# A change to a kernel

A Trainium2 kernel in raw Bass. Each change is traced through the code before it is run; then its result is given, and at the end why.

## The inputs

From the reference program:

~~~python
kernel_name = 'mk_adaln_attn_ffn_d2_seqx_r4_9a46e1'
~~~

The reference program's inputs, by name, type and shape:

~~~text
x: float32 [8, 512, 256]
cond_512: float32 [8, 128]
itok_BxS_0_999: int32 [8, 512]
itok_BxS_0_4: int32 [8, 512]
cond_64: float32 [8, 64]
fside_Bx32_0: float32 [8, 32]
mask_BxS_ik0: int32 [8, 512]
L0_cond_k_aff_w: float32 [256, 128]
L0_cond_k_aff_b: float32 [256]
L0_cond_k_w: float32 [256, 256]
L0_cond_k_b: float32 [256]
L0_cond_o_aff_w: float32 [256, 128]
L0_cond_o_aff_b: float32 [256]
L0_cond_o_w: float32 [256, 256]
L0_cond_o_b: float32 [256]
L0_attn_w_qkv: float32 [768, 256]
L0_attn_b_qkv: float32 [768]
L0_attn_w1_write: float32 [64, 256]
L0_attn_w2_write: float32 [64, 256]
L0_attn_w1_read: float32 [64, 256]
L0_attn_w2_read: float32 [64, 256]
L0_attn_w_out: float32 [256, 256]
L0_attn_b_out: float32 [256]
L0_attn_decay_logits: float32 [16]
L0_attn_bias_scale: float32 [16]
L0_cond2_pw_g: float32 [250, 256]
L0_cond2_pw_b: float32 [250, 256]
L0_cond2_cp_g: float32 [5, 256]
L0_cond2_cp_b: float32 [5, 256]
L0_cond2_tm_g: float32 [5, 256]
L0_cond2_tm_b: float32 [5, 256]
L0_cond2_ms_g: float32 [3, 256]
L0_cond2_ms_b: float32 [3, 256]
L0_cond2_mem_W1: float32 [128, 256]
L0_cond2_mem_b1: float32 [256]
L0_cond2_mem_W2: float32 [256, 256]
L0_cond2_mem_b2: float32 [256]
L0_cond2_mem_g: float32 [256]
L0_cond2_mem_be: float32 [256]
L0_cond2_noi_W1: float32 [64, 256]
L0_cond2_noi_b1: float32 [256]
L0_cond2_noi_W2: float32 [256, 256]
L0_cond2_noi_b2: float32 [256]
L0_cond2_noi_g: float32 [256]
L0_cond2_noi_be: float32 [256]
L0_cond2_res_W1: float32 [32, 256]
L0_cond2_res_b1: float32 [256]
L0_cond2_res_W2: float32 [256, 256]
L0_cond2_res_b2: float32 [256]
L0_cond2_res_g: float32 [256]
L0_cond2_res_be: float32 [256]
L0_cond2_int_W1: float32 [1536, 256]
L0_cond2_int_b1: float32 [256]
L0_cond2_int_W2: float32 [256, 256]
L0_cond2_int_b2: float32 [256]
L0_cond2_int_g: float32 [256]
L0_cond2_int_be: float32 [256]
L0_cond2_aw: float32 [6]
L0_ffn_Wr: float32 [256, 8]
L0_ffn_br: float32 [8]
L0_ffn_W1: float32 [8, 256, 1024]
L0_ffn_b1: float32 [8, 1024]
L0_ffn_W2: float32 [8, 1024, 256]
L0_ffn_b2: float32 [8, 256]
L1_cond_down_project: float32 [256, 64]
L1_cond_down_gamma: float32 [128, 64]
L1_cond_down_beta: float32 [128, 64]
L1_cond_up_project: float32 [64, 256]
L1_cond_up_gamma: float32 [128, 256]
L1_cond_up_beta: float32 [128, 256]
L1_attn_Wq: float32 [256, 256]
L1_attn_bq: float32 [256]
L1_attn_Wk: float32 [256, 256]
L1_attn_bk: float32 [256]
L1_attn_Wv: float32 [256, 256]
L1_attn_bv: float32 [256]
L1_attn_Wo: float32 [256, 256]
L1_attn_bo: float32 [256]
L1_attn_orf: float32 [64, 16]
L1_cond2_W_dec: float32 [128, 7710]
L1_cond2_b_dec: float32 [7710]
L1_cond2_V: float32 [30, 256]
L1_ffn_weight_q: int8 [256, 256]
L1_ffn_weight_scale: float32 [256]
L1_ffn_bias: float32 [256]
~~~

## The kernel

This version passes the check below. Parts that the changes do not touch are left out, as marked.

~~~python
from contextlib import ExitStack
import numpy as np
import concourse.bass as bass
from concourse import mybir
F32 = mybir.dt.float32
BF16 = mybir.dt.bfloat16
I32 = mybir.dt.int32
I8 = mybir.dt.int8
U32 = mybir.dt.uint32
ALU = mybir.AluOpType
ACT = mybir.ActivationFunctionType
X = mybir.AxisListType.X
P = 128
B, S, D = 8, 512, 256
T = S // P
K2 = D // P
H, DH = 16, 16
HG = 4
# ... lines 19 to 23 left out
M = 64
# ... lines 25 to 29 left out
KR = 30
# ... lines 31 to 49 left out
def spread(ap, at, n, step=0):
    dims = [list(d) for d in ap.ap]
    dims.insert(at, [step, n])
    return bass.AP(ap.tensor, ap.offset, dims)
def program(nc, a, out, scratch_kind="Internal", parts="ABC"):
# ... lines 55 to 60 left out
    prow_d = nc.dram_tensor("prow_d", [B, 2 * D + 2 * M + 2 * D], F32, kind=scratch_kind).ap()
# ... lines 62 to 65 left out
    with top:
        def sb_in(ctx, name, shape, dt=F32):
            return ctx.enter_context(nc.sbuf_tensor(name, shape, dt))
        bank = [top.enter_context(nc.psum_tensor(f"bank{i}", [P, 512], F32)) for i in range(8)]
        ident = sb_in(top, "ident", [P, P])
        pcol = sb_in(top, "pcol", [P, B, 8])
        eps_ln = sb_in(top, "eps_ln", [P, 2])
# ... lines 73 to 84 left out
            def done(ins):
                n[0] += 1
                ins.then_inc(sem, 1)
                return n[0]
            def settle():
                eng.wait_ge(sem, n[0])
            return done, settle
        if True:
            l0 = ExitStack()
            with l0:
                sb = lambda name, shape, dt=F32: sb_in(l0, name, shape, dt)
                kow = sb("kow", [P, 2, K2, D])
# ... lines 97 to 103 left out
                obcol = sb("obcol", [P, 3 * K2 + 1])
                gcol, becol = obcol[:, K2:2 * K2], obcol[:, 2 * K2:3 * K2]
# ... lines 106 to 113 left out
                facw = sb("facw", [P, H])
                fack = sb("fack", [P, HG, 5])
# ... lines 116 to 121 stand in the diff
                    cond = sbt("cond", [P, 3, B])
                    affw = sbt("affw", [P, 2, K2, P])
# ... lines 124 to 128 left out
                    ib1 = sbt("ib1", [P, K2])
# ... lines 130 to 140 left out
                    drow = sbt("drow", [B, D])
                    dco = sbt("dco", [P, K2, B])
# ... lines 143 to 147 left out
                    mmv = sbt("mmv", [B, 3, 4])
                    dgu = sbt("dgu", [P, 2 * M + 2 * D])
                    dguo = sbt("dguo", [B, 2 * M + 2 * D])
                    wdc = sbt("wdc", [P, KR, D + 1])
                    bdc = sbt("bdc", [P, K2, KR])
                    bdl = sbt("bdl", [KR, 1])
                    vv = sbt("vv", [KR, D])
                    uu = sbt("uu", [P, K2, B, KR])
# ... lines 156 to 168 stand in the diff
                        with nc.Block() as block:
                            @block.sync
                            def _(sp):
                                for dst, name in ((cond, "cond"), (affw, "affw"), (affb, "affb"), (kow, "kow"),
# ... lines 173 to 178 stand in the diff
                                sp.dma_start(mrow[:], spread(a["mrow"], 0, B)).then_inc(s("load2"), 16)
                                for dst, name in ((dgu, "dgu"), (wdc, "wdc"), (bdc, "bdc"), (bdl, "bdl"), (vv, "vv")):
                                    sp.dma_start(dst[:], a[name]).then_inc(s("load3"), 16)
                                for dst, name in ((wvl, "wvl"), (wout, "wout"), (wint2, "wint2"), (wr, "wr"),
                                                  (obcol, "obcol"), (sel, "sel"), (tri, "tri"), (negb, "negb"), (identb, "identb"), (bvcol, "bvcol")):
                                    sp.dma_start(dst[:], a[name]).then_inc(s("load4"), 16)
# ... lines 185 to 205 stand in the diff
                                sp.wait_ge(s("load1"), 128)
                                sp.wait_ge(s("load2"), 128)
                                sp.wait_ge(s("load3"), 80)
                            @block.gpsimd
                            def _(pool):
                                pool.memset(zero[:], 0.0).then_inc(s("zero_ok"), 1)
# ... lines 212 to 217 stand in the diff
                                for w in range(2):
                                    for m in range(K2):
# ... lines 220 to 233 left out
                                for j, k in enumerate((P, 64, 32)):
                                    mm = pe.matmul(bank[3 + j][0:B, 0:D], cond[0:k, j, :], m1[0:k, j, :], start=True, stop=True)
                                    mm.then_inc(s("m1_mm"), 1)
# ... lines 237 to 242 stand in the diff
                                mm.then_inc(s("u_mm"), 1)
                                pe.wait_ge(s("g1_ok"), 1)
                                pe.wait_ge(s("u_ok"), 1)
                                for j in range(3):
                                    for m in range(K2):
                                        mm = pe.transpose(bank[6][:, (j * K2 + m) * B:(j * K2 + m + 1) * B],
# ... lines 249 to 254 stand in the diff
                                    mm.then_inc(s("ut_mm"), 1)
# ... lines 256 to 261 left out
                                pe.wait_ge(s("ut_ok"), NG)
                                pe.matmul(bank[7][0:B, 0:D], ul[:, :], vv[:, :], start=True, stop=True).then_inc(s("brow_mm"), 1)
                                for n in range(B * K2):
                                    if n >= 3:
                                        pe.wait_ge(s("wde_ok"), n - 2)
                                    pe.matmul(bank[n % 3][:, 0:D], ut[:, n // 4, (n % 4) * P:(n % 4 + 1) * P], vv[:, :], start=True, stop=True)\
                                        .then_inc(s("wde_mm"), 1)
# ... lines 269 to 283 left out
                                hw = M + D
# ... lines 285 to 288 left out
                                pe.wait_ge(s("bvw_ok"), 1)
# ... lines 290 to 295 stand in the diff
                                act.wait_ge(s("ones_ok"), 3)
                                act.wait_ge(s("load1"), 128)
                                act.activation(kow2[:], kow[:], ACT.Square).then_inc(s("sq_ok"), 1)
                                act.wait_ge(s("absx"), 1)
                                act.activation(tmp[:], tmp[:], ACT.Exp, scale=-1.0).then_inc(s("expx"), 1)
                                act.wait_ge(s("awsub"), 1)
                                done(act.activation(aws[:], aws[:], ACT.Exp, accum_out=awr[:, 0:1]))
                                settle()
                                act.activation(tmp2[:], tmp[:], ACT.Ln, bias=1.0).then_inc(s("lnx"), 1)
                                act.wait_ge(s("lnd_ok"), 1)
                                act.wait_ge(s("load2"), 128)
                                for h in range(H):
                                    act.activation(wdiag[:, h, :], posd[:], ACT.Exp, scale=lnd[:, h:h + 1])
                                act.activation(facr[:], lnd[:, 0:H], ACT.Exp, scale=cst[:, 0:1])
                                act.activation(facw[:], lnd[:, 0:H], ACT.Exp, scale=cst[:, 1:2])
                                for v in range(3):
                                    last = act.activation(fack[:, :, v], lnd[:, H:H + HG], ACT.Exp, scale=float(P * v))
                                last.then_inc(s("pow_ok"), 1)
                                act.wait_ge(s("dem_mm"), 2)
                                act.activation(drow[:], bank[1][0:B, 0:D], ACT.Sqrt, bias=eps_ln[0:B, 1:2])
                                act.activation(dco[:], bank[2][:, 0:K2 * B].rearrange("p (o b) -> p o b", b=B), ACT.Sqrt,
# ... lines 317 to 327 stand in the diff
                                dve.wait_ge(s("load1"), 128)
                                dve.tensor_scalar(tmp2[:], dlr[:], -1.0, None, ALU.mult).then_inc(s("neg"), 1)
                                done(dve.tensor_reduce(awr[:, 1:2], row("aw"), X, ALU.max))
# ... lines 331 to 333 left out
                                dve.tensor_scalar(aws[:], row("aw"), awr[:, 1:2], None, ALU.subtract).then_inc(s("awsub"), 1)
                                done(dve.tensor_scalar(lnd[:], dlr[:], 0.0, None, ALU.min))
                                dve.wait_ge(s("style_mm"), 1)
                                for w in range(2):
                                    for m in range(K2):
                                        n = w * K2 + m
                                        done(dve.tensor_scalar(pcol[:, :, n], bank[0][:, n * B:(n + 1) * B],
                                                               affb[:, w, m:m + 1], None, ALU.add))
                                settle()
                                sty = pcol[:, :, 0:4].rearrange("p b (w m) -> p w m b", w=2)
                                for w in range(2):
                                    last = dve.tensor_tensor(style2[:, w], sty[:, w], sty[:, w], ALU.mult)
                                last.then_inc(s("sq_ok"), 1)
                                dve.wait_ge(s("lnx"), 1)
# ... lines 348 to 356 stand in the diff
                                for j in range(2, 5):
# ... lines 358 to 374 left out
                                done(dve.tensor_tensor(facr[:], facr[:], row("bs"), ALU.mult))
# ... lines 376 to 378 left out
                                dve.wait_ge(s("m1_mm"), 3)
# ... lines 380 to 393 stand in the diff
                                settle()
# ... lines 395 to 397 left out
                                for j in range(3):
                                    last = dve.bn_aggr(mmv[:, j, 0:2], mstat[:, j, :])
# ... lines 400 to 455 stand in the diff
                dpad = att_buf[:, (NPR + 3) * S:(NPR + 3) * S + (T + 1) * P]
                qT = sb("qT", [P, HG, S])
# ... lines 458 to 465 left out
                lines = qT[:].rearrange("p g s -> p (g s)")[:, S:S + 2 * T * 2 * H * NOFF].rearrange("p (n t s c) -> p n t s c", n=2, t=T, c=NOFF)
# ... lines 467 to 495 left out
                units = [(2 * (2 * d + x) + c, i) for d in range(H // 4) for i in (3, 0, 2, 1) for c in range(2) for x in range(2)]
# ... lines 497 to 504 stand in the diff
                tiles_upto = lambda k: sum(JT[0:k])
                W1, W2, RT = K2 * HID, KH * D, 3
                ew1 = [v.rearrange("p (m h) -> p m h", m=K2) for v in (big[:, 0:W1], kkf[:, 0:W1])]
                ew2 = [v.rearrange("p (m f) -> p m f", m=KH) for v in (big[:, W1:W1 + W2], kkf[:, W1:W1 + W2])]
                eb1 = [big[:, W1 + W2 + KH * n:W1 + W2 + KH * n + KH] for n in range(2)]
# ... lines 510 to 523 left out
                def iteration(b1, b2, b3):
                    lctx = ExitStack()
                    with lctx:
# ... lines 527 to 542 left out
                        with nc.Block() as block:
                            @block.sync
# ... lines 545 to 551 stand in the diff
                                if b3 is not None:
                                    sp.dma_start(x1_d[b3], x1[:]).then_inc(s("x1_out"), 16)
                                def expert_loads():
                                    def store(k):
                                        e, lo, hi = JOBS[k]
                                        sp.wait_ge(s("e_y_ok"), tiles_upto(k + 1))
                                        sp.dma_start(y_e[e][:, lo:hi], yy[k % 2][:, 0:hi - lo]).then_inc(s(f"e_out{k % 2}"), 16)
# ... lines 559 to 599 left out
                            def _(pool):
# ... lines 601 to 608 left out
                                if b2 is not None:
                                    pool.memset(cT[:, :, 0:1], 0.0).then_inc(s("c0_ok"), 1)
                                    for t in range(T):
                                        last = pool.memset(vp[:, t, :, DH:2 * DH], 0.0)
                                    last.then_inc(s("gap_ok"), 1)
# ... lines 614 to 619 left out
                                def products(t):
                                    for n, (lo, hi) in enumerate(PARTS):
                                        if t:
                                            pool.wait_ge(s("sc_low"), 2 * (t - 1) + n + 1)
                                        pool.tensor_tensor(prod[:, lo:hi], spread(kx[:, t, 0:D], 1, hi - lo),
                                                           spread(kx[:, t, DH * lo:DH * lo + D], 1, hi - lo, DH), ALU.mult)\
                                            .then_inc(s("prod_ok"), 1)
# ... lines 627 to 651 left out
                                if b1 is not None:
# ... lines 653 to 656 left out
                                    pool.tensor_copy(sc[:, :, 1:8, H:2 * H], sc[:, :, 1:8, 0:H]).then_inc(s("sc_wide"), 1)
                                    pool.wait_ge(s("sc_wide"), 1)
                                    for d in range(1, 8):
                                        last = pool.tensor_copy(sc[:, :, H - d, 0:H], sc[:, :, d, H - d:2 * H - d])
                                    last.then_inc(s("sc_full"), 1)
                                    pool.wait_ge(s("ex_ok"), 1)
                                    for t in range(T):
                                        for c in range(2):
                                            if t:
                                                pool.wait_ge(s("pv_used"), 4 * (t - 1) + 2 * (c + 1))
                                            kv = kx[:, t, c * P:c * P + P].rearrange("p (h d) -> p h d", d=DH)
# ... lines 668 to 1001 left out
                            def _(act):
                                done, settle = chain_of(act, s("act_own"))
                                def token_stream():
# ... lines 1005 to 1018 left out
                                    for o in range(K2):
                                        yield AT["c_out"] + 2 * o
                                        act.wait_ge(s("c_mm"), o + 1)
                                        act.activation(cT[:, o, 1:S + 1], bank[SIDE[o]][:], ACT.Identity,
                                                       bias=obcol[:, o:o + 1], scale=pc1[:, 4 + o:5 + o])
                                def router_stream():
# ... lines 1025 to 1052 left out
                                    for m in range(K2):
                                        act.wait_ge(s("fT_mm"), m + 1)
                                        act.activation(hT[:, m, :], bank[SIDE[m]][:], ACT.Identity, bias=becol[:, m:m + 1],
                                                       scale=gcol[:, m:m + 1]).then_inc(s("fT_ok"), 1)
# ... lines 1057 to 1072 left out
                                def expert_stream():
                                    def relu(k, *os):
                                        n = JT[k] * P
                                        for o in os:
# ... lines 1077 to 1080 left out
                                            act.activation(hid[:, o, 0:n], bank[2 + o % 2][:, 0:n], ACT.Relu,
                                                           bias=eb1[k % 2][:, o:o + 1]).then_inc(s("e_h_ok"), 1)
# ... lines 1083 to 1100 left out
                                def turned(u):
# ... lines 1102 to 1105 left out
                                    act.copy(prT[:, u % 3, 0:n], bank[3 + u % 2][:, 0:n]).then_inc(s("prT_ok"), 1)
                                def raw_out(c):
                                    act.wait_ge(s("val_mm"), (c + 1) * N // 4)
                                    act.copy(aT2[:, c, :], bank[5][:]).then_inc(s("raw_ok"), 1)
                                def sums_out(c):
                                    act.wait_ge(s("rT_mm"), c + 1)
                                    act.copy(rT, bank[2][0:H // 2, :]).then_inc(s("rT_ok"), 1)
# ... lines 1113 to 1127 left out
                                if b2 is not None:
                                    act.wait_ge(s("line_mm"), 1)
                                    for c in range(2):
                                        both = bank[c][:].rearrange("p (t f) -> p t f", t=2)
                                        for dst, src in ((0, 0), (64, 192), (128, 64)):
                                            n = 128 if dst == 128 else 64
                                            act.copy(pts[:, 2 * c:2 * c + 2, dst:dst + n], both[:, :, src:src + n]).then_inc(s("line_ok"), 1)
                                    act.wait_ge(s("len2"), 1)
                                    act.activation(ln[:], ln[:], ACT.Sqrt).then_inc(s("len_ok"), 1)
# ... lines 1137 to 1143 left out
                                    act.copy(qT[:, 0, :], bank[0][:]).then_inc(s("q_ok"), 1)
# ... lines 1145 to 1154 left out
                            def _(dve):
                                done, settle = chain_of(dve, s("dve_own"))
                                def token_weights():
                                    done(dve.tensor_copy(pc1[:], pcol[:, b1, :]))
                                    settle()
                                    for m in range(K2):
                                        done(dve.tensor_scalar(wk[:, m, :], kow[:, 0, m, :], pc1[:, m:m + 1], None, ALU.mult))
# ... lines 1162 to 1168 stand in the diff
                                    for c in range(2):
                                        last = dve.tensor_tensor(kx[:, 2 * c:2 * c + 2, 0:D],
                                                                 bank[SIDE[c]][:].rearrange("p (t f) -> p t f", t=2),
                                                                 spread(row("kb"), 1, 2), ALU.add)
                                    last.then_inc(s("kx_half"), 1)
                                    for t in range(T):
                                        for n, (lo, hi) in enumerate(PARTS):
                                            yield AT["sums"][2 * t + n]
                                            dve.wait_ge(s("prod_ok"), 2 * t + n + 1)
                                            dve.tensor_reduce(sc[:, t, lo:hi, 0:H], prod[:, lo:hi].rearrange("p o (h d) -> p o h d", d=DH),
                                                              X, ALU.add).then_inc(s("sc_low"), 1)
                                    yield AT["full"]
                                    dve.wait_ge(s("sc_full"), 1)
# ... lines 1182 to 1185 left out
                                    for t in range(T):
                                        last = dve.tensor_tensor(ex[:, t], sc[:, t, :, 0:H], spread(mx[:, t, :], 1, H), ALU.subtract)
                                    last.then_inc(s("ex_in"), 1)
                                    yield AT["den"]
                                    dve.wait_ge(s("ex_ok"), 1)
# ... lines 1191 to 1194 left out
                                    for t in range(T):
                                        for c in range(4):
                                            yield AT["pv"][4 * t + c]
                                            dve.wait_ge(s("pv_ok"), 2 * t + c // 2 + 1)
                                            w = D // 4
                                            dve.tensor_reduce(nA1[:, t, c * w:(c + 1) * w], pv[:, c * w:(c + 1) * w, :],
                                                              X, ALU.add).then_inc(s("pv_used"), 1)
                                    yield AT["norm"]
                                    settle()
                                    dve.wait_ge(s("pv_used"), 4 * T)
                                    nv = nA1.rearrange("p t (h d) -> p (t h) d", d=DH)
                                    dve.tensor_tensor(nv, nv, spread(rs[:].rearrange("p t h -> p (t h)"), 2, DH), ALU.mult)\
                                        .then_inc(s("on_ok"), 1)
                                def moments(src, var):
# ... lines 1209 to 1211 left out
                                    for t in range(T):
                                        last = dve.bn_aggr(mv[:, t, 0:2], stat[:, t, :])
                                    last.then_inc(s(var), 1)
# ... lines 1215 to 1348 left out
                                def features():
# ... lines 1350 to 1383 left out
                                    for t in range(T):
                                        dve.wait_ge(s("qk_mm"), t + 1)
                                        last = dve.tensor_tensor(qk[:, 0, t, :, :, 0:DH], by_head(bank[QK_BANK[t]][:])[:, :, 0],
# ... lines 1387 to 1390 left out
                                    for t in range(T):
                                        for line in range(2):
                                            last = dve.tensor_tensor(qk[:, 1:HG, t, line, :, 0:DH], by_head(bank[QK_BANK[t]][:])[:, line, 1:HG],
                                                                     by_head(row("bqk"))[:, line, 1:HG], ALU.add)
                                    last.then_inc(s("qk_ok"), 1)
                                    advance(side, AT["h1"])
                                def feature_stream():
                                    for g in range(1, HG):
                                        yield AT["gq_out"][g]
                                        dve.wait_ge(s("qkT_mm"), 2 * g + 1)
                                        dve.tensor_copy(qT[:, g, :], bank[SIDE[0]][:]).then_inc(s("q_ok"), 1)
                                def invert(c):
                                    dve.wait_ge(s("exp_ok"), (c + 1) * N // 2)
                                    dve.reciprocal(rinv[:, :, 8 * c:8 * c + 8], rsum[:, :, 8 * c:8 * c + 8]).then_inc(s("rinv_ok"), 1)
# ... lines 1405 to 1453 left out
                                if b2 is not None:
# ... lines 1455 to 1460 left out
                                    for c in range(2):
                                        dve.wait_ge(s("out_mm"), c + 1)
                                        last = dve.tensor_tensor(x1[:, 2 * c:2 * c + 2, :], bank[c][:].rearrange("p (t f) -> p t f", t=2),
                                                                 xN[:, 2 * c:2 * c + 2, :], ALU.add)
# ... lines 1465 to 1471 stand in the diff
                    iteration(None, B - 1, B - 2)
                    iteration(None, None, B - 1)
        if "C" in parts:
            layer1(nc, a, out, bank, ident, sb_in, Sems, chain_of, x1_d, gate_d, y_d, prow_d, wdec_d, PR, R1, n1)
# ... lines 1476 to 1481 left out
def layer1(nc, a, out, bank, ident, sb_in, Sems, chain_of, x1_d, gate_d, y_d, prow_d, wdec_d, PR, R1, n1):
    NP = H // 2
    l1 = ExitStack()
    with l1:
        sb = lambda name, shape, dt=F32: sb_in(l1, name, shape, dt)
# ... lines 1487 to 1502 left out
        row = lambda f: rows[:, R1[f][0]:R1[f][1]]
# ... lines 1504 to 1535 left out
        def fetch_rows(sp, v, s, b):
            sp.dma_start(v["x2"], x1_d[b]).then_inc(s("x_in"), 16)
# ... lines 1538 to 1921 left out
                                dve.tensor_copy(v["kv"][at, :, by], src[at, 0, :, by])
# ... lines 1923 to 1985 left out
    o["kow"] = np.stack([tiles(i[f"L0_cond_{k}_w"].T) for k in "ko"], 1)
# ... lines 1987 to 2080 left out
~~~

## The check

Each version is built for the chip and then run in the instruction-level simulator with its race detector on. The run must end, and the outputs must be finite and agree with the reference within bounds. A version can fail by a data race, a semaphore race, a deadlock, NaN or inf, wrong values, a read of memory that it has not written, or a refusal by the build. The simulator fills memory that was never written with NaN and refuses most reads of bytes that still belong to an earlier tile.

## Change 1, to the kernel above

~~~diff
--- before.py
+++ after.py
@@ -116,6 +116,27 @@
                 sel = sb("sel", [H // 2, P])
                 sign = sb("sign", [P, 2 * H, NOFF])
                 row = lambda f: rows[:, R0[f][0]:R0[f][1]]
+                cT = sb("cT", [P, K2, S + 1])
+                x1 = sb("x1", [P, T, D])
+                xt_na = sb("xt_na", [P, T * D])
+                xT = xt_na[:].rearrange("p (m s) -> p m s", m=K2)
+                nA1 = xt_na[:].rearrange("p (t f) -> p t f", t=T)
+                kx = sb("kx", [P, T, 2 * D])
+                big = sb("big", [P, 9 * D + T * H * 2 * H])
+                prod = big[:, 0:9 * D].rearrange("p (o f) -> p o f", f=D)
+                wk = big[:, 0:K2 * D].rearrange("p (m f) -> p m f", f=D)
+                sc = big[:, 9 * D:].rearrange("p (t o h) -> p t o h", o=H, h=2 * H)
+                pv = big[:, 0:H * D].rearrange("p (f o) -> p f o", o=H)
+                ex_at = sb("ex_at", [P, T * D])
+                ex = ex_at[:].rearrange("p (t o h) -> p t o h", o=H, h=H)
+                aT1 = ex_at[:].rearrange("p (m s) -> p m s", m=K2)
+                mx = sb("mx", [P, T, H])
+                rs = sb("rs", [P, T, H])
+                wo = sb("wo", [P, K2, D])
+                pc1 = sb("pc1", [P, 8])
+                demk = sb("demk", [P, D])
+                PARTS = ((0, 5), (5, 9))
+                SIDE = (6, 7)
                 st = ExitStack()
                 with st:
                     sbt = lambda name, shape, dt=F32: sb_in(st, name, shape, dt)
@@ -156,13 +177,14 @@
                     ul = sbt("ul", [KR, B])
                     NG = 4
                     ut = sbt("ut", [KR, NG, 4 * P])
-                    wde = sbt("wde", [P, 4 * NG, D])
+                    wde = wdc[:].rearrange("p k d -> p (k d)")[:, 0:4 * NG * D].rearrange("p (n d) -> p n d", d=D)
                     assert 4 * NG == B * K2
                     brow = sbt("brow", [B, D])
                     zero = sbt("zero", [P, D])
                     bvcol = sbt("bvcol", [P, K2])
                     bvw = sbt("bvw", [P, K2, P])
                     UT_BANK = (0, 1, 2, 7)
+                    KX_AT = 18
                     sctx = ExitStack()
                     with sctx:
                         s = Sems(sctx, "s0")
@@ -173,6 +195,7 @@
                                                   (dlr, "dlr"), (cst, "cst"), (ident, "ident")):
                                     sp.dma_start(dst[:], a[name]).then_inc(s("load1"), 16)
                                 sp.dma_start(rows[:], spread(a["rows0"], 0, P)).then_inc(s("load1"), 16)
+                                sp.dma_start(xT, a["xT"][0].rearrange("p m s -> p m s")).then_inc(s("x_in"), 16)
                                 for dst, name in ((posd, "posd"), (low, "low"), (w1all, "w1all"), (m1, "m1"), (m2, "m2"),
                                                   (ib1, "ib1"), (wqk, "wqk")):
                                     sp.dma_start(dst[:], a[name]).then_inc(s("load2"), 16)
@@ -185,21 +208,23 @@
                                 sp.dma_start(iota[:], spread(a["iota"], 0, P)).then_inc(s("load4"), 16)
                                 sp.dma_start(spare[:].rearrange("p k t -> p (k t)"), a["spare"]).then_inc(s("load4"), 16)
                                 sp.dma_start(sign[:], spread(a["sign"], 0, P)).then_inc(s("load4"), 16)
+                                sp.wait_ge(s("drow_ok"), 1)
+                                sp.dma_start(prow_d[:, 0:D], drow[:]).then_inc(s("d_stored"), 16)
+                                sp.wait_ge(s("d_stored"), 16)
+                                sp.dma_start(demk[:], spread(prow_d[0, 0:D], 0, P)).then_inc(s("x_in"), 16)
                                 sp.wait_ge(s("zero_ok"), 1)
                                 for e in range(E):
                                     sp.dma_start(buf_d[e * ROWS:(e + 1) * ROWS].rearrange("(t p) d -> p t d", p=P), spread(zero[:], 1, ST))\
                                         .then_inc(s("zeroed"), 16)
-                                sp.wait_ge(s("drow_ok"), 1)
-                                sp.dma_start(prow_d[:, 0:D], drow[:]).then_inc(s("stored"), 16)
-                                sp.wait_ge(s("dguo_ok"), 1)
-                                sp.dma_start(prow_d[:, D:3 * D + 2 * M], dguo[:]).then_inc(s("stored"), 16)
                                 sp.wait_ge(s("brow_ok"), 1)
                                 sp.dma_start(prow_d[:, 3 * D + 2 * M:], brow[:]).then_inc(s("stored"), 16)
                                 for g in range(NG):
                                     sp.wait_ge(s("wde_ok"), 4 * (g + 1))
                                     sp.dma_start(wdec_d[2 * g:2 * g + 2].rearrange("b p m d -> p b m d"),
                                                  wde[:, 4 * g:4 * g + 4, :].rearrange("p (b m) d -> p b m d", m=K2)).then_inc(s("wstored"), 16)
-                                sp.wait_ge(s("stored"), 48)
+                                sp.wait_ge(s("dguo_ok"), 1)
+                                sp.dma_start(prow_d[:, D:3 * D + 2 * M], dguo[:]).then_inc(s("stored"), 16)
+                                sp.wait_ge(s("stored"), 32)
                                 sp.wait_ge(s("wstored"), 16 * NG)
                                 sp.wait_ge(s("load4"), 208)
                                 sp.wait_ge(s("zeroed"), 16 * E)
@@ -212,6 +237,29 @@
                                 pool.memset(ones[:], 1.0).then_inc(s("ones_ok"), 1)
                                 pool.memset(eps_ln[:, 0:1], LN_EPS).then_inc(s("ones_ok"), 1)
                                 pool.memset(eps_ln[:, 1:2], 1e-8).then_inc(s("ones_ok"), 1)
+                                pool.wait_ge(s("kx_dup"), 1)
+                                for t in range(T):
+                                    for n, (lo, hi) in enumerate(PARTS):
+                                        if t:
+                                            pool.wait_ge(s("sc_low"), 2 * (t - 1) + n + 1)
+                                        pool.tensor_tensor(prod[:, lo:hi], spread(kx[:, t, 0:D], 1, hi - lo),
+                                                           spread(kx[:, t, DH * lo:DH * lo + D], 1, hi - lo, DH), ALU.mult)\
+                                            .then_inc(s("prod_ok"), 1)
+                                pool.wait_ge(s("sc_low"), 2 * T)
+                                pool.tensor_copy(sc[:, :, 1:8, H:2 * H], sc[:, :, 1:8, 0:H]).then_inc(s("sc_wide"), 1)
+                                pool.wait_ge(s("sc_wide"), 1)
+                                for d in range(1, 8):
+                                    last = pool.tensor_copy(sc[:, :, H - d, 0:H], sc[:, :, d, H - d:2 * H - d])
+                                last.then_inc(s("sc_full"), 1)
+                                pool.wait_ge(s("ex_ok"), 1)
+                                for t in range(T):
+                                    for c in range(2):
+                                        if t:
+                                            pool.wait_ge(s("pv_used"), 4 * (t - 1) + 2 * (c + 1))
+                                        kv = kx[:, t, c * P:c * P + P].rearrange("p (h d) -> p h d", d=DH)
+                                        pool.tensor_tensor(pv[:, c * P:(c + 1) * P, :].rearrange("p (h d) o -> p o h d", d=DH),
+                                                           spread(ex[:, t, :, 8 * c:8 * c + 8], 3, DH), spread(kv, 1, H, DH), ALU.mult)\
+                                            .then_inc(s("pv_ok"), 1)
                             @block.tensor
                             def _(pe):
                                 pe.wait_ge(s("load1"), 128)
@@ -237,6 +285,14 @@
                                 pe.wait_ge(s("load3"), 80)
                                 for m in range(K2):
                                     for k in range(KR):
+                                        if m == 0 and k == KX_AT:
+                                            pe.wait_ge(s("x_in"), 32)
+                                            pe.wait_ge(s("wk_ok"), 1)
+                                            for t in range(T):
+                                                for c in range(K2):
+                                                    mm = pe.matmul(bank[t // 2][:, (t % 2) * D:(t % 2 + 1) * D], xT[:, c, t * P:(t + 1) * P],
+                                                                   wk[:, c, :], start=(c == 0), stop=(c == K2 - 1))
+                                            mm.then_inc(s("kx_mm"), 1)
                                         mm = pe.matmul(bank[6 + m][:, k * B:(k + 1) * B], wdc[:, k, m * P:(m + 1) * P],
                                                        cond[:, 0, :], start=True, stop=True)
                                 mm = pe.matmul(bank[7][0:KR, D:D + B], wdc[:, :, D], cond[:, 0, :], start=True, stop=True)
@@ -249,6 +305,7 @@
                                                           g1[:, j, m * P:(m + 1) * P], ident[0:B, 0:B])
                                 mm.then_inc(s("g1t_mm"), 1)
                                 pe.wait_ge(s("dem_sq"), 1)
+                                pe.wait_ge(s("kx_half"), 1)
                                 for g in range(NG):
                                     for n in range(4 * g, 4 * g + 4):
                                         mm = pe.transpose(bank[UT_BANK[g]][0:KR, (n % 4) * P:(n % 4 + 1) * P], uu[:, n % K2, n // K2, :], ident[:, :])
@@ -290,6 +347,18 @@
                                 for m in range(K2):
                                     mm = pe.matmul(bank[5][:, 0:D], bvw[:, m, :], wout[:, m, :], start=(m == 0), stop=(m == K2 - 1))
                                 mm.then_inc(s("bvo_mm"), 1)
+                                pe.wait_ge(s("on_ok"), 1)
+                                pe.wait_ge(s("cvec_used"), 1)
+                                for m in range(K2):
+                                    for t in range(T):
+                                        mm = pe.transpose(bank[SIDE[m]][:, t * P:(t + 1) * P], nA1[:, t, m * P:(m + 1) * P], ident[:])
+                                    mm.then_inc(s("aT_mm"), 1)
+                                pe.wait_ge(s("aT_ok"), 2)
+                                for o in range(K2):
+                                    for m in range(K2):
+                                        mm = pe.matmul(bank[SIDE[o]][:], wo[:, m, o * P:(o + 1) * P], aT1[:, m, :],
+                                                       start=(m == 0), stop=(m == K2 - 1))
+                                    mm.then_inc(s("c_mm"), 1)
                             @block.scalar
                             def _(act):
                                 done, settle = chain_of(act, s("act_own"))
@@ -317,11 +386,28 @@
                                                bias=eps_ln[:, 1:2]).then_inc(s("dem_sq"), 1)
                                 act.wait_ge(s("g1_pre"), 1)
                                 act.activation(g1[:], g1[:], ACT.Silu).then_inc(s("g1_ok"), 1)
+                                act.wait_ge(s("kx_half"), 1)
+                                act.copy(kx[:, :, D:2 * D], kx[:, :, 0:D]).then_inc(s("kx_dup"), 1)
                                 for g in range(NG):
                                     act.wait_ge(s("ut_mm"), g + 1)
                                     act.copy(ut[:, g, :], bank[UT_BANK[g]][0:KR, :]).then_inc(s("ut_ok"), 1)
-                                act.wait_ge(s("mvar"), 1)
-                                act.activation(mmv[:, :, 2:3], mmv[:, :, 1:2], ACT.Sqrt, bias=eps_ln[0:B, 0:1]).then_inc(s("msd"), 1)
+                                act.wait_ge(s("ex_in"), 1)
+                                act.activation(ex[:], ex[:], ACT.Exp, scale=0.25).then_inc(s("ex_ok"), 1)
+                                for n in range(B * K2):
+                                    if n == 4:
+                                        act.wait_ge(s("mvar"), 1)
+                                        act.activation(mmv[:, :, 2:3], mmv[:, :, 1:2], ACT.Sqrt, bias=eps_ln[0:B, 0:1]).then_inc(s("msd"), 1)
+                                    act.wait_ge(s("wde_mm"), n + 1)
+                                    act.copy(wde[:, n, :], bank[n % 3][:, 0:D]).then_inc(s("wde_ok"), 1)
+                                for m in range(K2):
+                                    act.wait_ge(s("aT_mm"), m + 1)
+                                    act.copy(aT1[:, m, :], bank[SIDE[m]][:]).then_inc(s("aT_ok"), 1)
+                                act.wait_ge(s("wk_ok"), 1)
+                                act.wait_ge(s("load4"), 208)
+                                for o in range(K2):
+                                    act.wait_ge(s("c_mm"), o + 1)
+                                    act.activation(cT[:, o, 1:S + 1], bank[SIDE[o]][:], ACT.Identity,
+                                                   bias=obcol[:, o:o + 1], scale=pc1[:, 4 + o:5 + o])
                             @block.vector
                             def _(dve):
                                 done, settle = chain_of(dve, s("dve_own"))
@@ -348,9 +434,15 @@
                                 dve.tensor_tensor(lnd[:], lnd[:], tmp2[:], ALU.subtract).then_inc(s("lnd_ok"), 1)
                                 dve.wait_ge(s("dem_sq"), 1)
                                 dve.reciprocal(drow[:], drow[:]).then_inc(s("drow_ok"), 1)
-                                dve.reciprocal(pcol[:, :, 4:6].rearrange("p b o -> p o b"), dco[:])
+                                dve.reciprocal(pcol[:, :, 4:6].rearrange("p b o -> p o b"), dco[:]).then_inc(s("d_own"), 1)
                                 done(dve.reciprocal(awr[:, 2:3], awr[:, 0:1]))
                                 settle()
+                                dve.wait_ge(s("d_own"), 1)
+                                done(dve.tensor_copy(pc1[:], pcol[:, 0, :]))
+                                settle()
+                                for m in range(K2):
+                                    done(dve.tensor_scalar(wk[:, m, :], kow[:, 0, m, :], pc1[:, m:m + 1], None, ALU.mult))
+                                    dve.tensor_scalar(wo[:, m, :], kow[:, 1, m, :], pc1[:, 2 + m:3 + m], None, ALU.mult)
                                 done(dve.tensor_scalar(aws[:], aws[:], awr[:, 2:3], None, ALU.mult))
                                 settle()
                                 dve.wait_ge(s("load2"), 128)
@@ -380,14 +472,42 @@
                                 for j in range(3):
                                     last = dve.tensor_tensor(g1[:, j, :], bank[3 + j][0:B, 0:D], mrow[:, j, 0, :], ALU.add)
                                 last.then_inc(s("g1_pre"), 1)
+                                dve.wait_ge(s("x_in"), 32)
+                                dve.tensor_tensor(wk, wk, spread(demk[:], 1, K2), ALU.mult).then_inc(s("wk_ok"), 1)
+                                dve.wait_ge(s("kx_mm"), 1)
+                                for c in range(2):
+                                    last = dve.tensor_tensor(kx[:, 2 * c:2 * c + 2, 0:D], bank[c][:].rearrange("p (t f) -> p t f", t=2),
+                                                             spread(row("kb"), 1, 2), ALU.add)
+                                last.then_inc(s("kx_half"), 1)
+                                def head_sums(*ns):
+                                    for t, n in (divmod(i, 2) for i in ns):
+                                        lo, hi = PARTS[n]
+                                        dve.wait_ge(s("prod_ok"), 2 * t + n + 1)
+                                        dve.tensor_reduce(sc[:, t, lo:hi, 0:H], prod[:, lo:hi].rearrange("p o (h d) -> p o h d", d=DH),
+                                                          X, ALU.add).then_inc(s("sc_low"), 1)
+                                def value_sums(*ns):
+                                    for t, c in (divmod(i, 4) for i in ns):
+                                        dve.wait_ge(s("pv_ok"), 2 * t + c // 2 + 1)
+                                        w = D // 4
+                                        dve.tensor_reduce(nA1[:, t, c * w:(c + 1) * w], pv[:, c * w:(c + 1) * w, :],
+                                                          X, ALU.add).then_inc(s("pv_used"), 1)
+                                head_sums(*range(2 * T - 1))
                                 dve.wait_ge(s("u_mm"), 1)
                                 for m in range(K2):
                                     dve.tensor_tensor(uu[:, m].rearrange("p b k -> p k b"),
                                                       bank[6 + m][:, 0:KR * B].rearrange("p (k b) -> p k b", b=B),
                                                       spread(bdc[:, m, :], 2, B), ALU.add)
                                 dve.tensor_scalar(ul[:], bank[7][0:KR, D:D + B], bdl[:, 0:1], None, ALU.add).then_inc(s("u_ok"), 1)
+                                head_sums(2 * T - 1)
                                 dve.wait_ge(s("g1t_mm"), 1)
                                 dve.tensor_copy(g1t[:].rearrange("p j m b -> p (j m b)"), bank[6][:, 0:3 * K2 * B]).then_inc(s("g1t_ok"), 1)
+                                dve.wait_ge(s("sc_full"), 1)
+                                for t in range(T):
+                                    done(dve.tensor_reduce(mx[:, t, :], sc[:, t, :, 0:H].rearrange("p o h -> p h o"), X, ALU.max))
+                                settle()
+                                for t in range(T):
+                                    last = dve.tensor_tensor(ex[:, t], sc[:, t, :, 0:H], spread(mx[:, t, :], 1, H), ALU.subtract)
+                                last.then_inc(s("ex_in"), 1)
                                 dve.wait_ge(s("m2_mm"), 1)
                                 for j in range(3):
                                     done(dve.tensor_tensor(g2[:, j, :], bank[3 + j][0:B, 0:D], mrow[:, j, 1, :], ALU.add))
@@ -400,56 +520,52 @@
                                 last.then_inc(s("mvar"), 1)
                                 dve.wait_ge(s("brow_mm"), 1)
                                 dve.tensor_copy(brow[:], bank[7][0:B, 0:D]).then_inc(s("brow_ok"), 1)
-                                for n in range(B * K2):
-                                    dve.wait_ge(s("wde_mm"), n + 1)
-                                    dve.tensor_copy(wde[:, n, :], bank[n % 3][:, 0:D]).then_inc(s("wde_ok"), 1)
+                                value_sums(0, 1)
+                                dve.wait_ge(s("ex_ok"), 1)
+                                for t in range(T):
+                                    done(dve.tensor_reduce(mx[:, t, :], ex[:, t].rearrange("p o h -> p h o"), X, ALU.add))
+                                value_sums(2, 3)
+                                settle()
+                                done(dve.reciprocal(rs[:], mx[:]))
                                 dve.wait_ge(s("msd"), 1)
                                 done(dve.reciprocal(mmv[:, :, 3:4], mmv[:, :, 2:3]))
+                                value_sums(4, 5)
                                 settle()
                                 for j in range(3):
                                     done(dve.tensor_scalar(g2[:, j, :], g2[:, j, :], mmv[:, j, 0:1], mmv[:, j, 3:4],
                                                            ALU.subtract, ALU.mult))
+                                value_sums(6, 7)
                                 settle()
                                 done(dve.tensor_tensor(g2[:], g2[:], mrow[:, :, 2, :], ALU.mult))
+                                value_sums(8, 9)
                                 settle()
                                 dve.tensor_tensor(g2[:], g2[:], mrow[:, :, 3, :], ALU.add).then_inc(s("g2_ok"), 1)
+                                dve.wait_ge(s("load4"), 208)
+                                dve.tensor_copy(bvw[:], spread(bvcol[:], 2, P)).then_inc(s("bvw_ok"), 1)
+                                value_sums(10, 11)
                                 dve.wait_ge(s("g2t_mm"), 1)
                                 dve.tensor_copy(g2t[:].rearrange("p j m b -> p (j m b)"), bank[6][:, 0:3 * K2 * B]).then_inc(s("g2t_ok"), 1)
+                                value_sums(12, 13, 14, 15)
+                                settle()
+                                dve.wait_ge(s("pv_used"), 4 * T)
+                                nv = nA1.rearrange("p t (h d) -> p (t h) d", d=DH)
+                                dve.tensor_tensor(nv, nv, spread(rs[:].rearrange("p t h -> p (t h)"), 2, DH), ALU.mult)\
+                                    .then_inc(s("on_ok"), 1)
                                 dve.wait_ge(s("cvec_mm"), 1)
                                 for o in range(K2):
-                                    dve.tensor_scalar(pcol[:, :, 6 + o], bank[7][:, o * B:(o + 1) * B], ib1[:, o:o + 1], None, ALU.add)
+                                    last = dve.tensor_scalar(pcol[:, :, 6 + o], bank[7][:, o * B:(o + 1) * B], ib1[:, o:o + 1], None, ALU.add)
+                                last.then_inc(s("cvec_used"), 1)
                                 dve.wait_ge(s("dgu_mm"), 1)
                                 hw = M + D
                                 dve.tensor_copy(dguo[:, 0:hw], bank[3][0:B, 0:hw])
                                 dve.tensor_copy(dguo[:, hw:2 * hw], bank[4][0:B, 0:hw]).then_inc(s("dguo_ok"), 1)
-                                dve.wait_ge(s("load4"), 208)
-                                dve.tensor_copy(bvw[:], spread(bvcol[:], 2, P)).then_inc(s("bvw_ok"), 1)
                                 dve.wait_ge(s("bvo_mm"), 1)
                                 dve.tensor_tensor(row("bout"), row("bout"), bank[5][:, 0:D], ALU.add)
                         s.clear()
-                cT = sb("cT", [P, K2, S + 1])
-                x1 = sb("x1", [P, T, D])
-                xt_na = sb("xt_na", [P, T * D])
-                xT = xt_na[:].rearrange("p (m s) -> p m s", m=K2)
-                nA1 = xt_na[:].rearrange("p (t f) -> p t f", t=T)
-                kx = sb("kx", [P, T, 2 * D])
-                big = sb("big", [P, 9 * D + T * H * 2 * H])
-                prod = big[:, 0:9 * D].rearrange("p (o f) -> p o f", f=D)
-                wk = big[:, 0:K2 * D].rearrange("p (m f) -> p m f", f=D)
-                sc = big[:, 9 * D:].rearrange("p (t o h) -> p t o h", o=H, h=2 * H)
-                pv = big[:, 0:H * D].rearrange("p (f o) -> p f o", o=H)
-                ex_at = sb("ex_at", [P, T * D])
-                ex = ex_at[:].rearrange("p (t o h) -> p t o h", o=H, h=H)
-                aT1 = ex_at[:].rearrange("p (m s) -> p m s", m=K2)
-                mx = sb("mx", [P, T, H])
-                rs = sb("rs", [P, T, H])
-                wo = sb("wo", [P, K2, D])
-                pc1 = sb("pc1", [P, 8])
                 pts = kx[:].rearrange("p t f -> p (t f)")[:, 0:T * D].rearrange("p (t f) -> p t f", t=T)
                 vp = sb("vp", [P, T, H // 2, 3 * DH])
                 v_of = lambda t, c: vp[:, t, :, 2 * DH * c:2 * DH * c + DH]
-                att_buf = sb("att_buf", [P, T * 2 * H * 32 + D])
-                demk = att_buf[:, T * 2 * H * 32:]
+                att_buf = sb("att_buf", [P, T * 2 * H * 32 + P])
                 NPR = 4
                 pr = att_buf[:, 0:NPR * S].rearrange("p (n s) -> p n s", n=NPR)
                 prT = att_buf[:, NPR * S:(NPR + 3) * S].rearrange("p (n s) -> p n s", n=3)
@@ -497,8 +613,6 @@
                 N = len(units)
                 long_before = [sum(i == T - 1 for _, i in units[0:u]) for u in range(N)]
                 QK_BANK = (4, 5, 2, 3)
-                PARTS = ((0, 5), (5, 9))
-                SIDE = (6, 7)
                 kkf, abf, exf = kk[:].rearrange("p g s -> p (g s)"), att_buf[:], ex_at[:]
                 JOBS = [(e, lo, hi) for lo, hi in ((0, 3), (3, ST)) for e in range(E)]
                 JT = [hi - lo for _, lo, hi in JOBS]
@@ -545,7 +659,7 @@
                             def _(sp):
                                 if b1 is not None:
                                     sp.dma_start(xT, a["xT"][b1].rearrange("p m s -> p m s")).then_inc(s("x_in"), 16)
-                                    sp.dma_start(demk, spread(prow_d[b1, 0:D], 0, P)).then_inc(s("x_in"), 16)
+                                    sp.dma_start(demk[:], spread(prow_d[b1, 0:D], 0, P)).then_inc(s("x_in"), 16)
                                 if b3 is not None:
                                     sp.dma_start(ids[:], a["ids"][b3]).then_inc(s("ids_in"), 16)
                                     sp.dma_start(boff[:], spread(a["boff"][b3, :], 0, P)).then_inc(s("ids_in"), 16)
@@ -1162,7 +1276,7 @@
                                         dve.tensor_scalar(wo[:, m, :], kow[:, 1, m, :], pc1[:, 2 + m:3 + m], None, ALU.mult)
                                     settle()
                                     dve.wait_ge(s("x_in"), 32)
-                                    dve.tensor_tensor(wk, wk, spread(demk, 1, K2), ALU.mult).then_inc(s("wk_ok"), 1)
+                                    dve.tensor_tensor(wk, wk, spread(demk[:], 1, K2), ALU.mult).then_inc(s("wk_ok"), 1)
                                 def token_stream():
                                     yield AT["kx"]
                                     dve.wait_ge(s("kx_mm"), 1)
@@ -1465,7 +1579,6 @@
                                     last.then_inc(s("x1_ok"), 1)
                         s.clear()
                 if "A" in parts:
-                    iteration(0, None, None)
                     iteration(1, 0, None)
                     with nc.Fori(1, B - 1, hint_back_edge=True) as b:
                         iteration(b + 1, b, b - 1)
~~~

### Trace

1. The hunks, in order.
   - Allocations: `cT` through `pc1`, plus a separate `demk`, now sit before the setup stack. `PARTS` and `SIDE` move with them.
   - `wde` becomes a view of `wdc`. `KX_AT = 18` is added.
   - SP: `xT` load and `demk` load on `x_in`; `drow` store on `d_stored`; the `dguo` store moves last; `stored` now counts 32.
   - Pool: products into `big`, `sc` widening, `pv` products.
   - PE: kx matmuls into banks 0 and 1; a `kx_half` wait; `aT` transposes and `c` matmuls in banks 6 and 7.
   - ACT: `kx` copy, Exp, the `wde` copies, `aT1`, `cT`.
   - DVE: `pc1`, `wk`, `wo`, head sums, maxima, value sums, `on_ok`; `bvw` moves up; `cvec_used` is new.
   - Later: `att_buf` loses the demk part, `demk[:]` is used, and `iteration(0, None, None)` is dropped.

2. `wde` over `wdc`. `wdc` holds 30*257 = 7710 floats and `wde` uses 4096, so it fits. The last PE reader is the `wdc[:, :, D]` matmul at `u_mm`. ACT's first write waits `wde_mm` 1, from a matmul issued later. The Trainium skill's TensorE page states that matmuls start and complete in program order, so the write follows the reads. SP stores group g after `wde_ok` 4(g+1), reached at 4, 8, 12, 16. Closed.

3. SP counts. `stored` now takes brow and dguo, 32. `x_in` takes `xT` and `demk`, 32, and both readers wait for the full 32. `demk` is fetched only after `d_stored` 16. Can SP stall here? It waits `drow_ok`, which DVE gives after `dem_sq`, ahead of every new DVE wait on `x_in`. All loads but `demk` are issued before that wait. No cycle.

4. kx matmuls, at m=0, k=18. t=0 and 1 go to bank 0, t=2 and 3 to bank 1. Each (start, stop) pair is finished before the next start in the same bank, so cleared bits harm nothing. Bank 0's old style columns are read by DVE and settled before `wk_ok`; bank 1 is read by ACT before `dem_sq`, which DVE awaits before `wk_ok`. The u matmuls around them are single groups in bank 6. Closed by `pe.wait_ge(s("wk_ok"), 1)`.

5. kx leaves the banks. DVE adds `kb` and raises `kx_half`; ACT copies the second half and raises `kx_dup`; Pool starts. PE waits `kx_half` before it transposes into banks 0 and 1. `wk` shares `big` with `prod`; Pool's first write follows PE's `wk` read through `kx_mm`, `kx_half`, `kx_dup`. Closed.

6. Head sums. Pool's first trip needs no `sc_low`. At t=1, n=0 it needs 1; at t=3, n=1 it needs 6. DVE's `head_sums(0..6)` waits `prod_ok` 1 to 7, then DVE waits `u_mm` and raises `u_ok`, then index 7 waits 8. Pool's trip 8 needs only 6 sums, so it does not wait on `u_ok`. PE's wait on `u_ok` blocks nothing that Pool needs for these products or the widening. Then `sc_low` 8 opens the widening. No deadlock.

7. `ex` and `pv`. DVE settles the maxima, writes `ex`, and ACT reaches `ex_in` after four `ut_mm`, whose PE side needs `dem_sq` and `kx_half`. `pv` covers `big` 0 to 4095 of 4352 and overlaps `sc` from 2304. Pool writes it after `ex_ok`, which follows DVE's `sc` reads through `ex_in`. `value_sums`: indices 0,1 need `pv_ok` 1; 8,9 need 5; 14,15 need 8. Pool at t=1, c=0 needs `pv_used` 2 and at t=3, c=1 needs 12. All are served in order. `nA1` shares bytes with `xT`, last read at `kx_mm`, which DVE already awaited.

8. ACT's `wde` loop. At n=4 ACT waits `mvar`, which DVE raises before its `brow_mm` wait. PE at n=3 needs `wde_ok` 1, and at n=6 needs 4, all supplied by n=0 to 3. `msd` then lets DVE continue. The lines that place `m2_mm` on PE are left out; the old DVE order already needed it before `brow_mm`. No cycle shown.

9. Tail. PE waits `on_ok` and `cvec_used` before writing banks 6 and 7; the cvec read of bank 7 ends at `cvec_used`, and the earlier `g2t` read of bank 6 is before it on DVE. `aT1` overwrites `ex`, whose last Pool read precedes `pv_ok` 8, `on_ok` and `aT_mm`. `bvw` waits `load4` 208. Closed.

10. New source reads. DVE now runs, right after the demodulation reciprocals:
    `done(dve.tensor_copy(pc1[:], pcol[:, 0, :]))`
    `pcol` is `[P, B, 8]`, so the copy reads columns 0 to 7 of sample 0. Who wrote them?
    - Columns 0 to 3: the `affb` additions with n = 0..3, settled.
    - Columns 4 and 5: the reciprocal of `dco`, now with `d_own`, awaited.
    - Columns 6 and 7: `last = dve.tensor_scalar(pcol[:, :, 6 + o], bank[7]...)`, behind `cvec_mm`, near the end of the same DVE program.
    
    Before the change this copy was in `token_weights` of a later block, after that write. Now it comes first.

11. Could anything else fill columns 6 and 7? Pool's program before the products is the memsets of `zero`, `ones` and `eps_ln`. SP's load lists never name `pcol`. ACT's printed program up to `dem_sq` writes `kow2`, `tmp`, `aws`, `tmp2`, the powers, `drow` and `dco`. TensorE has no SBUF write port, by the Trainium skill's SBUF page. DVE's lines 331 to 333 are left out, between the `aw` maximum and `awsub`; they must hold the source of `absx`, and nothing printed suggests a fill of `pcol`. Lines 73 to 84 are left out too, around the semaphore helpers. On the printed lines, 2 of the 8 floats per partition have no writer.

12. Does it matter that the values look unused? Setup consumes `pc1[:, 0:4]` and `pc1[:, 4 + o]` only, and iteration 1 refills `pc1`. So outputs may stay finite. The read itself is still of bytes never written, which hold NaN, and the check counts such a read as a failure.

13. Space. The early buffers add about 45 KiB to the setup scope and `wde` frees 16 KiB. The setup total cannot be formed because allocations are left out.

14. Weighing. Orders, banks and counts closed in steps 2 to 9. One fault stands, on every schedule: the DVE copy in step 10 precedes the write of `pcol` columns 6 and 7. It is met early in setup, before any kx work. The forecast is a refused read of unwritten memory; the remaining doubt is an unseen fill or a check that tolerates a copy whose NaN goes nowhere.

Verdict before the run: it reads memory that it has not written, or goes out of bounds (chance of passing: 20 in 100).

### Result

The version read memory that it had not written, or went out of bounds.

~~~text
RuntimeError: Attempt to read data for sbuf tensor pcol (id: 7) accessed memory that's partially uninitialized
~~~

## Trying a fix

Step 10 found this fault: the message's `pcol` is the source of the early `pc1` copy, and "partially uninitialized" matches columns 6 and 7. Setup needs only `pc1` columns 0 to 5, so narrowing the copy suffices; `cvec_mm` comes too late to await there.

~~~diff
--- before.py
+++ after.py
@@ -439,5 +439,5 @@
                                 settle()
                                 dve.wait_ge(s("d_own"), 1)
-                                done(dve.tensor_copy(pc1[:], pcol[:, 0, :]))
+                                done(dve.tensor_copy(pc1[:, 0:6], pcol[:, 0, 0:6]))
                                 settle()
                                 for m in range(K2):
~~~

The copy now reads columns 0 to 3, settled after the `affb` additions, and 4 and 5, awaited through `d_own`. The `wk`, `wo` and `cT` lines read no later column of `pc1`, and `token_weights` refills all 8 afterwards. No count or allocation changes. The early stop may have hidden a second fault in the moved work, whose surrounding lines are partly left out; the printed orders closed in steps 2 to 9, so a pass is likelier. Chance of passing: 82 in 100.

The patched version passed the check.

The run confirms that the narrowed copy removes the refused read and that no second failure shows in the simulator; the patched version was not run on a chip. This cures the fault: nothing now reads the unwritten columns, no wait is added, and the early `kx` work stays. That `cvec_mm` comes "too late to await there" is likely, but its place on PE rests on left-out lines. Nothing that setup uses is given up.

## Why change 1 failed

The rule comes from the check: a `tensor_copy` that reads never-written bytes is an error, whether or not the value is used. Formerly the copy ran in `token_weights`, in a later block, after setup had written every column.

On a chip (not run) the copy would put stale bytes into two columns that no printed setup line reads, so by the code only the checker objects.

The trace in hindsight. Steps 10 and 11 decided it. Step 12 rightly separated unused values from a refused read, and the result settles the doubt of step 14 about a tolerated copy.

Step 1 is false in "`att_buf` loses the demk part": the tail goes from D = 256 to P = 128 floats, so the buffer drops from 4352 to 4224, exactly where `dpad` ends (3584 + 640). Step 11 leaves `awr`, filled by `accum_out`, out of ACT's writes, without effect.

Steps 8, 11 and 13 leaned on left-out lines. The patched version's pass bears out in the simulator the closures of steps 2 to 9 and settles the space doubt of step 13.

To carry over. When a read moves to an earlier phase, such as this copy of a parameter row, list the writer of each element that it covers and check that each one precedes the new place; elements that nobody uses afterwards still count as read by this checker.
